# A change to a kernel

A Trainium2 kernel in raw Bass. Each change is traced through the code before it is run; then its result is given, and at the end why.

## The inputs

From the reference program:

~~~python
kernel_name = 'mk_adj_resnorm_d2_adj_r2_a6f018'
~~~

The reference program's inputs, by name, type and shape:

~~~text
x: float32 [16, 512, 128]
adj: float32 [512, 512]
L0_gnn_alpha_train: float32 [512]
L0_gnn_w: float32 [128, 128]
L0_gnn_d: float32 [128]
L0_gnn_fc_in_w: float32 [128, 128]
L0_gnn_fc_in_b: float32 [128]
L1_gnn_W1: float32 [256, 128]
L1_gnn_b1: float32 [256]
L1_gnn_g1: float32 [256]
L1_gnn_be1: float32 [256]
L1_gnn_W2: float32 [128, 256]
L1_gnn_b2: float32 [128]
L1_gnn_g2: float32 [128]
L1_gnn_be2: float32 [128]
~~~

## The kernel

This version passes the check below. Parts that the changes do not touch are left out, as marked.

~~~python
from contextlib import ExitStack
from math import comb
import concourse.bass as bass
from concourse import mybir
F32 = mybir.dt.float32
F16 = mybir.dt.float16
BF16 = mybir.dt.bfloat16
ALU = mybir.AluOpType
ACT = mybir.ActivationFunctionType
AX_X = mybir.AxisListType.X
EULER_STEPS = 8
DT = 1.0 / EULER_STEPS
EPS = 1e-5
X_SCALE = 2.0 ** 6
L_SCALE = 2.0 ** 10
C_SCALE = 2.0 ** 8
W_SCALE = 2.0 ** 8
G_SCALE = 2.0 ** 4
def resnorm_kernel(nc, x, adj, alpha, w, d, fc_w, fc_b, W1, b1, g1, be1, W2, b2, g2, be2, out):
    B, N, D = x.shape
    H = W1.shape[0]
    P = 128
    T = N // P
    HT = H // P
    GB = 4
    G = B // GB
    K3 = 3
    COEFS = EULER_STEPS + 1
    CW = D + 1
    NB = 8
    assert D == P and GB * P == N == 512 and K3 * K3 == COEFS and T == 4
    PLAN = ([("rows1", 7), ("m1_0", 1), ("wt", 0)] + [(f"m1_{t}", 1 + t) for t in range(1, T)] + [("r", 7), ("pow0", 2), ("pow1", 3)]
            + list(zip([f"m2_{t}" for t in range(T)], (0, 5, 6, 1)))
# ... lines 34 to 36 left out
               ("m3_0", 0), ("m3_1", 2), ("m3_2", 5), ("m3_3", 4), ("dinv", 6)]
            + list(zip([f"bias_{t}" for t in range(T)], (7, 3, 1, 5))))
    U = {name: n for n, (name, _) in enumerate(PLAN)}
    BANK = dict(PLAN)
    FORMER = {name: max([m for m in range(n) if PLAN[m][1] == b], default=None) for n, (name, b) in enumerate(PLAN)}
    Y_PLAN = [("p1a", 2), ("p4a", 0), ("p1b", 5), ("p4b", 7), ("p2a", 4), ("p2b", 3), ("p6a", 1), ("p7a", 6),
              ("p5a", 2), ("p6b", 5), ("p7b", 4), ("p3a", 3), ("p5b", 1), ("p3b", 6)]
    Y_READS = [("c11a", 2), ("c11b", 2), ("u2a", 1), ("u3a", 1), ("c21a", 1), ("c22a", 1), ("u2b", 1), ("u3b", 1),
               ("c21b", 1), ("c12a", 1), ("c22b", 1), ("c12b", 1)]
    Y_SPLIT = ["c11a", "c11b", "c21a", "c22a", "c21b", "c12a", "c22b", "c12b"]
    Y_LOW = {name: n + 1 - len(Y_SPLIT) for n, name in enumerate(Y_SPLIT)}
    BLOCKS = {"11": (0, 0), "12": (0, 1), "21": (1, 0), "22": (1, 1)}
    S2_ORDER = ("11", "12", "22", "21")
    S_BANK = {"c": {"11": 2, "12": 3, "22": 1, "21": 6}, "d": {"21": 0, "12": 2, "11": 5, "22": 3}}
    P_PLAN = {"c": [("p1c", 0), ("p2c", 2), ("p6c", 5), ("p7c", 4), ("p4c", 6), ("p5c", 7), ("p3c", 3)],
              "d": [("p1d", 4), ("p2d", 5), ("p6d", 6), ("p7d", 7), ("p4d", 0), ("p5d", 1), ("p3d", 2)]}
    G_PLAN = (Y_PLAN + list(zip([f"s2_{q}" for q in S2_ORDER], (0, 5, 4, 7))) + [("ec", 1)] + P_PLAN["c"]
              + P_PLAN["d"] + [("ed", 3)] + [(f"agg{b}", 4 + b) for b in range(GB)]
              + [(f"z{n}", n) for n in range(GB * HT)])
    G_READS = (Y_READS + [(f"s2_{q}", 1) for q in S2_ORDER]
               + [("p1c", 1), ("c11c", 1), ("u2c", 1), ("u3c", 1), ("c21c", 1), ("vc", 1), ("c22c", 1), ("c12c", 1)]
               + [("p1d", 1), ("c11d", 1), ("u2d", 1), ("u3d", 1), ("c21d", 1), ("vd", 1), ("c12d", 1), ("c22d", 1)]
               + [(f"agg{b}", 1) for b in range(GB)] + [(f"z{n}", 1) for n in range(GB * HT)])
    G_BANK = dict(G_PLAN)
    G_NTH = {name: n + 1 for n, (name, _) in enumerate(G_PLAN)}
    G_READ = {name: sum(k for _, k in G_READS[:n + 1]) for n, (name, _) in enumerate(G_READS)}
    PER = len(G_PLAN)
    HALF = NB // 2
    V_S = len(Y_PLAN)
    SETUP = len(PLAN) - V_S
    assert sum(k for _, k in Y_READS) == V_S and sum(k for _, k in G_READS) == PER
    LAST_IN = {k: max(n for n, (_, b) in enumerate(PLAN) if b == k) for k in range(NB)}
    S_FREED = {0: "c21a", 2: "c22a", 5: "u2b", 4: "u3b", 7: "c21b", 3: "c12a", 1: "c22b", 6: "c12b"}
    H_FREED = {0: "p1c", 2: "c11c", 5: "u2c", 4: "u3c", 6: "c21c", 7: "c22c", 1: "vc", 3: "c12c"}
    T_SCALE = 4.0
    CONSTS = 6
    STRIP = 32
    STACK = K3 * STRIP
    U_OUT = SETUP + G * PER
    U_FIN = U_OUT + B
    PAIRS = B // 2
    PLACES = NB // 2
    assert PAIRS == 2 * PLACES
    EARLY = B - GB
    TILES = B
    Z_SCALE = W_SCALE * X_SCALE
    ctx = ExitStack()
    with ctx:
        def sb(name, shape, dt=F32):
            return ctx.enter_context(nc.sbuf_tensor(name, shape, dt))
        def sem(name):
            return ctx.enter_context(nc.semaphore(name))
        banks = ctx.enter_context(nc.psum_tensor("banks", [P, NB, 512], F32))
        def room(name, cols=512):
            return banks[:, BANK[name], 0:cols]
        z_all = sb("z_all", [P, HT, B * N])
        x1_all = sb("x1_all", [P, G, 2, 2, GB, 2, D], F16)
        x1_kept = [nc.dram_tensor(f"x1_kept{g}", [P, 2 * T * GB * D], F16, kind="Internal").ap() for g in range(G)]
# ... lines 95 to 100 left out
        s2_x1 = sb("s2_x1", [P, 2, 2, GB, 2, D], F16)
# ... lines 102 to 128 left out
        agg = feats[:, 2]
# ... lines 130 to 133 left out
        QUARTER = GB * N
        def quarter(h, q):
            return z_all[:, h, q * QUARTER:(q + 1) * QUARTER]
        used = [0, 0, 0, 0]
        def place_view(n, cols):
            a = used[n]
            used[n] += cols
            assert used[n] <= QUARTER
            return quarter(*((0, 0), (1, 0), (1, 2), (0, 3))[n])[:, a:a + cols]
        def setup_view(cols):
            return place_view(next(n for n in range(3) if used[n] + cols <= QUARTER), cols)
        def early_view(cols):
            return place_view(3, cols)
# ... lines 147 to 191 left out
        h_block = {q: s01[:, 0, n] for n, q in enumerate(BLOCKS)}
        t_block = {q: s01[:, 1, n] for n, q in enumerate(BLOCKS)}
        def split_block(q, h):
            i, j = BLOCKS[q]
            return s2_flat.rearrange("p (h i j c) -> p h i j c", h=2, i=2, j=2)[:, h, i, j]
        def tile_rows(tile):
            return tile.rearrange("p (b c) -> p b c", b=2)
        def both_batches(rows):
            return rows.unsqueeze(1).broadcast_to((P, 2, 2 * D))
        def bias_block(i, k):
            return both_batches(bias[:, k, 2 * i:2 * i + 2, :].rearrange("p t d -> p (t d)"))
        def l3_block(i, j):
            return l3_sum[:, 2 * j:2 * j + 2, i * (N // 2):(i + 1) * (N // 2)]
        L3_PLACE = {3: l3_block(0, 0), 1: l3_block(1, 0), 2: l3_block(1, 1), 4: l3_block(0, 1)}
        B_SUMS = ((2, "22"), (3, "12"), (4, "21"), (1, "11"))
        B_PLACE = dict(B_SUMS)
        B_SPLIT = ("11", "21", "22")
        def x_block(i, j):
            return x_raw[:, 2 * j:2 * j + 2, 2 * i:2 * i + 2, :]
        def m_block(p, i):
            k, j = {1: (0, 0), 3: (0, 1), 2: (1, 1), 4: (1, 0)}[i]
            return m_sum[p][:, 2 * k:2 * k + 2, j * (N // 2):(j + 1) * (N // 2)]
        X_SUMS = ((1, x_block(1, 1)), (3, x_block(1, 0)), (2, x_block(0, 0)), (4, x_block(0, 1)))
        X_PLACE = dict(X_SUMS)
        X_NTH = {i: n + 1 for n, (i, _) in enumerate(X_SUMS)}
        X_ORDER = (2, 3, 1, 4)
        def halves(tile):
            return tile.rearrange("p (b n) -> p b n", b=2)
        def y_block(name, h):
            i, j, p = int(name[1]) - 1, int(name[2]) - 1, "ab".index(name[3])
            return feats[:, 1 + p, 2 * i:2 * i + 2, h, j * (N // 2):(j + 1) * (N // 2)]
# ... lines 223 to 235 left out
        bank_read = sem("bank_read")
# ... lines 237 to 285 left out
        x1_ready = sem("x1_ready")
        x1_hi = sem("x1_hi")
# ... lines 288 to 316 left out
        def _(sp):
# ... lines 318 to 330 left out
            def transpose_x():
                sp.dma_start(x_feats.rearrange("p h t b n -> p (h t b) n"),
                             x_nodes[:, :, :, :, :].rearrange("p h t b d -> p (h t b d)"),
                             transpose=True).then_inc(x_transposed, 16)
            def save_x1(g):
                sp.wait_ge(x1_lo, g * T + T)
                sp.dma_start(x1_kept[g], s2_flat).then_inc(x1_saved, 16)
# ... lines 338 to 348 left out
            sp.wait_ge(x1_saved, 16 * G)
            for g in range(G):
                sp.dma_start(x1_flat[:, g], x1_kept[g]).then_inc(x1_loaded, 16)
            for pair in range(PAIRS - 1):
                sp.wait_ge(fin_act, pair + 1)
                g, t = divmod(pair * 2, T)
                for j in range(2):
                    sp.dma_start(out_tiled[g, t + j], y_fin[:, pair % PLACES, j]).then_inc(stored[pair % PLACES], 16)
            sp.wait_ge(fin_act, PAIRS)
            sp.dma_start(out_tiled[G - 1, T - 2], y_fin[:, PLACES - 1, 0]).then_inc(last_stored, 16)
            sp.wait_ge(last_rows_ready, 1)
            sp.dma_start(out_tiled[G - 1, T - 1][:, GB // 2:GB], y_fin[:, PLACES - 1, 1, GB // 2:GB]).then_inc(last_stored, 16)
            for q in range(PLACES):
                sp.wait_ge(stored[q], 32 * (PAIRS // PLACES) - (32 if q == PLACES - 1 else 0))
            sp.wait_ge(last_stored, 16 * 3)
        LN_ORDER = ("11", "21", "12", "22")
        L3_ORDER = (2, 3, 4, 1)
        ROWS = 2 * GB
        FIN_STEPS = [(p, (0, ROWS)) for p in range(PAIRS - 2)] + [
            (PAIRS - 2, (0, GB)), (PAIRS - 2, (GB, ROWS)), (PAIRS - 1, (0, GB)), (PAIRS - 1, (GB, GB + 2)),
            (PAIRS - 1, (GB + 2, ROWS))]
        LATE_PAIRS = PAIRS - 2
        EPS_OUT = EPS * (G_SCALE * X_SCALE) ** 2
        FIN_DONE = {p: max(n for n, step in enumerate(FIN_STEPS) if step[0] == p) + 1 for p in range(PAIRS)}
        def out_place(n, b):
            k = HALF if n == TILES - 1 and b >= GB // 2 else (HALF + n) % NB
            return banks[:, k, b * D:(b + 1) * D]
        def out_banks(p):
            a = (HALF + 2 * p) % NB
            return banks[:, a:a + 2, :].rearrange("p b n -> p (b n)")
        act_order = ([f"m1_{t}" for t in range(T)] + [f"m2_{t}" for t in range(T)]
                     + [f"m2_whole_{t}" for t in range(T)] + [f"y1_{b}" for b in range(GB)] + [f"at_{t}" for t in range(T)] + ["w12"] + [f"y2_{b}" for b in range(GB)]
                     + [f"c{i}" for i in range(K3)] + ["u", "g"] + [f"m3_{t}" for t in range(T)])
        act_nth = {name: n + 1 for n, name in enumerate(act_order)}
        Y_ACT = ["p1a", "p1b"] + Y_SPLIT
        act_nth_v = {v: n + 1 for n, v in enumerate(
            Y_ACT + [f"agg{b}" for b in range(GB)] + [f"z{n}" for n in range(GB * HT)])}
        ACT_PER = len(act_nth_v)
        ACT_SETUP = len(act_order) - len(Y_ACT)
# ... lines 388 to 398 left out
            def block_sums(p):
                b11, b12, b21, b22 = (m_block(p, i) for i in (1, 3, 4, 2))
                pool.tensor_tensor(b11, b12, b11, ALU.subtract).then_inc(m_summed, 1)
                pool.wait_ge(m_summed, p * 4 + 1)
                pool.tensor_tensor(b12, b22, b12, ALU.subtract).then_inc(m_summed, 1)
                pool.wait_ge(m_summed, p * 4 + 2)
                pool.tensor_tensor(b22, b22, b11, ALU.subtract).then_inc(m_summed, 1)
                pool.wait_ge(m_summed, p * 4 + 3)
                pool.tensor_tensor(b21, b21, b22, ALU.subtract).then_inc(m_summed, 1)
# ... lines 408 to 415 left out
            def layernorm_columns(t, n):
                pool.wait_ge(ln_var, n + 1)
                pool.tensor_tensor(rstd[:, t, 0:GB], var[:, t, 0:GB], half[:, 0:GB], ALU.pow).then_inc(ln_rstd, 1)
                pool.wait_ge(ln_rstd, n + 1)
                pool.tensor_tensor(shift[:, t, 0:GB], neg_mean[:, t, 0:GB], rstd[:, t, 0:GB],
                                   ALU.mult).then_inc(ln_shift, 1)
            def x1_low(n, q, nth):
                pool.wait_ge(x1_hi, nth + 1)
                pool.tensor_tensor(split_block(q, 1), h_block[q], split_block(q, 0),
                                   ALU.subtract).then_inc(x1_lo, 1)
# ... lines 426 to 440 left out
            def block_low(blocks, q, nth):
                pool.wait_ge(b_hi, nth)
                pool.tensor_tensor(split_block(q, 1), blocks[q], split_block(q, 0), ALU.subtract).then_inc(b_lo, 1)
            def x_sums(g):
                a11, a12, a21, a22 = (X_PLACE[i] for i in (2, 4, 3, 1))
                pool.wait_ge(x_lo, g + 1)
                pool.tensor_tensor(a22, a21, a22, ALU.add).then_inc(x_summed, 1)
                pool.wait_ge(x_summed, g * 4 - 3)
                pool.tensor_tensor(a21, a11, a21, ALU.subtract).then_inc(x_summed, 1)
                pool.wait_ge(x_summed, g * 4 - 2)
                pool.tensor_tensor(a11, a22, a11, ALU.subtract).then_inc(x_summed, 1)
                pool.wait_ge(x_summed, g * 4 - 1)
                pool.tensor_tensor(a12, a12, a11, ALU.subtract).then_inc(x_summed, 1)
            def y_low(name, g):
                pool.wait_ge(act_read, g * ACT_PER + (ACT_SETUP + act_nth_v[name]))
                pool.tensor_tensor(y_block(name, 1), halves(y_sum[name]), y_block(name, 0),
                                   ALU.subtract).then_inc(y_lo, 1)
# ... lines 458 to 498 left out
        X_HALVES = (slice(0, T // 2), slice(T // 2, T))
        def carry_act(n):
            nc.scalar.activation(scratch[:, n:n + 1], half[:, 0:1], ACT.Copy)
        def carry_dve(n):
            nc.vector.memset(scratch[:, n:n + 1], 0.0)
        @block.scalar
        def _(act):
# ... lines 506 to 512 left out
            def x_high():
                for ts in X_HALVES:
                    act.activation(x_nodes[:, 0, ts], x_raw[:, ts], ACT.Copy, scale=X_SCALE).then_inc(x_hi, 1)
            def take(name, dst, scale=1.0, cols=512):
                act.wait_ge(matmuls_done, U[name] + 1)
                act.activation(dst, room(name, cols), ACT.Copy, scale=scale).then_inc(act_read, 1)
# ... lines 519 to 536 left out
            def block_sums_high(p):
                act.wait_ge(m_summed, p * 4 + 4)
                for i in range(1, 5):
                    act.activation(m_win[p][:, i - 1, 0], m_block(p, i), ACT.Copy).then_inc(m_win_hi, 1)
# ... lines 541 to 567 left out
            def group(g, first, last):
                u0 = g * PER + SETUP
                def hi_of(v, dst, scale):
                    act.wait_ge(matmuls_done, u0 + G_NTH[v])
                    act.activation(dst, banks[:, G_BANK[v], :], ACT.Copy, scale=scale).then_inc(act_read, 1)
                def x_win_high(n):
                    i = X_ORDER[n]
                    act.wait_ge(x_summed, g * 4 + (X_NTH[i] - 4))
                    act.activation(x_win[:, 0, i - 1], X_PLACE[i], ACT.Copy, scale=X_SCALE).then_inc(x_win_hi, 1)
                def p1_out(y):
                    act.wait_ge(matmuls_done, u0 + G_NTH["p1" + y])
                    act.activation(y_p1[y], banks[:, G_BANK["p1" + y], :], ACT.Copy,
                                   scale=1.0 / L_SCALE).then_inc(act_read, 1)
                def y_high(name):
                    act.wait_ge(bank_read, u0 + G_READ[name])
                    act.activation(y_block(name, 0), halves(y_sum[name]), ACT.Copy).then_inc(act_read, 1)
                if not first:
# ... lines 585 to 592 left out
                def block_high(blocks, q, ready):
                    act.wait_ge(bank_read, u0 + G_READ[ready])
                    act.activation(split_block(q, 0), blocks[q], ACT.Copy).then_inc(b_hi, 1)
                def b_win_high(places, i, nth):
                    act.wait_ge(b_summed, g * 8 + nth)
                    act.activation(b_win_flat[:, i - 1, 0], places[B_PLACE[i]], ACT.Copy).then_inc(b_win_hi, 1)
                block_high(h_block, "11", "s2_11")
                b_win_high(t_block, 2, 2)
                b_win_high(t_block, 3, 3)
                block_high(h_block, "21", "s2_21")
                b_win_high(t_block, 4, 4)
                b_win_high(t_block, 1, 1)
                block_high(h_block, "22", "s2_22")
                if first:
                    for i in L3_ORDER:
# ... lines 608 to 610 left out
                        act.wait_ge(ahat_f32, t + 1)
                        act.activation(ahat[:, 0, t, :], at_sb[:, t, :], ACT.Copy).then_inc(ahat_hi, 1)
                block_high(t_block, "11", "c11c")
                block_high(t_block, "21", "c21c")
                for i, nth in ((2, 6), (3, 7), (4, 8), (1, 5)):
                    b_win_high(h_block, i, nth)
                block_high(t_block, "22", "c12c")
                for n, q in enumerate(LN_ORDER):
                    act.wait_ge(ln_shift, g * T + (n + 1))
                    for r in range(GB):
                        row = h_block[q][:, r * D:(r + 1) * D]
                        ins = act.activation(row, row, ACT.Identity, scale=rstd[:, n, r:r + 1],
                                             bias=shift[:, n, r:r + 1])
                    ins.then_inc(x1_ready, 1)
                    act.wait_ge(x1_ready, g * T + (n + 1))
                    act.activation(split_block(q, 0), h_block[q], ACT.Copy).then_inc(x1_hi, 1)
                for b in range(GB):
                    if b == 2 and not last:
                        act.wait_ge(x_loaded, g * (16 * GB) + 32 * GB)
                        x_high()
                    hi_of(f"agg{b}", agg[:, b, 0, :], 1.0 / L_SCALE)
                for b in range(GB):
                    for h in range(HT):
                        z = f"z{b * HT + h}"
                        act.wait_ge(bank_read if last else matmuls_done, u0 + (G_READ if last else G_NTH)[z])
                        act.activation(z_all[:, h, bass.ds(g * (GB * N) + b * N, N)], banks[:, G_BANK[z], :],
                                       ACT.Copy).then_inc(act_read, 1)
                act.wait_ge(x1_saved, g * 16 + 16)
                carry_act(2)
            group(0, True, False)
            with act.Fori(1, G - 1) as g:
                group(g, False, False)
            group(G - 1, False, True)
            def relu(p, h, a, e):
                return act.activation(y_full[:, p % 2, h, a:e], z_all[:, h, p * 2 * N + a:p * 2 * N + e], ACT.Relu,
                                      scale=bnw[:, 4, h:h + 1], bias=bnw[:, 5, h:h + 1])
            def hidden(p):
                if p >= 2:
                    act.wait_ge(matmuls_done, U_OUT + 2 * (p - 2) + 2)
                for h in range(HT):
                    relu(p, h, 0, 2 * N).then_inc(y_full_ready, 2)
            def out_high(p):
                act.wait_ge(bank_read, U_OUT + 2 * p + 2)
                act.activation(o_split[:, p, 0, :], out_banks(p), ACT.Copy, scale=X_SCALE / Z_SCALE).then_inc(o_hi, 1)
# ... lines 655 to 667 left out
            def normalise(p, n):
                j, b = n // GB, n % GB
                return act.activation(y_fin[:, p % PLACES, j, b], out_place(2 * p + j, b), ACT.Copy,
                                      scale=rstd[:, p % PLACES, n:n + 1])
# ... lines 672 to 690 left out
        def _(dve):
            steps = [0]
            def step(ins):
                steps[0] += 1
                ins.then_inc(dve_step, 1)
                dve.wait_ge(dve_step, steps[0])
# ... lines 697 to 721 left out
            def lo_of(name, dst, scale=1.0, cols=512):
                dve.wait_ge(act_read, act_nth[name])
                dve.scalar_tensor_tensor(dst[1], room(name, cols), scale, dst[0], ALU.mult,
                                         ALU.subtract).then_inc(bank_read, 1)
# ... lines 726 to 772 left out
            def x_low(g):
                for n, ts in enumerate(X_HALVES):
                    dve.wait_ge(x_hi, g * 2 + (n + 1))
                    last = dve.scalar_tensor_tensor(x_nodes[:, 1, ts].rearrange("p t b d -> p (t b d)"),
                                                    x_raw[:, ts].rearrange("p t b d -> p (t b d)"), X_SCALE,
                                                    x_nodes[:, 0, ts].rearrange("p t b d -> p (t b d)"),
                                                    ALU.mult, ALU.subtract)
                last.then_inc(x_lo, 1)
            def power(t, p):
                lo_of(f"m{p + 1}_{t}", (m_pow[:, p, 0, t, :], m_pow[:, p, 1, t, :]), 1.0 / L_SCALE)
            def r_powers(n):
                dve.wait_ge(matmuls_done, U[f"pow{n}"] + 1)
                dve.tensor_copy(r_pow[:, (1 << n) * D:(2 << n) * D],
                                room(f"pow{n}", (1 << n) * D)).then_inc(bank_read, 1)
            def force(i):
                for j in range(EULER_STEPS - i):
                    last = dve.scalar_tensor_tensor(forced[:, j, 0:D], r_pow[:, (i - 1) * D:i * D], DT * comb(i + j, j),
                                                    forced[:, j, 0:D], ALU.mult, ALU.add)
                step(last)
            def y_low(name, i, b):
                lo_of(name, (feats[:, i, b, 0, :], feats[:, i, b, 1, :]), 1.0 / L_SCALE)
# ... lines 794 to 861 left out
            def bn_constants():
                for n, (gain, shift) in enumerate(((bn_in[:, 1, :], bn_in[:, 2, :]), (bn_in2[:, 1:2], bn_in2[:, 2:3]))):
                    for k, (v, scale) in enumerate(((gain, (X_SCALE, G_SCALE * Z_SCALE)[n]), (gain, X_SCALE * Z_SCALE), (shift, X_SCALE))):
                        last = dve.tensor_scalar(bn_const[:, n, k, 0:v.shape[1]], v, scale, None, ALU.mult)
                step(last)
            dve.wait_ge(m_win_lo, 4)
            def early_aggregate(parts, place):
                k = len(parts)
                for h, part in enumerate(parts):
                    last = dve.bn_aggr(bnmv[:, h, :], part[:, 0:EARLY].rearrange("p b s -> p (b s)"))
                step(last)
                dve.memset(place[..., 3:4], float(EARLY * N))
                dve.tensor_copy(place[..., 4:5], bnmv[:, 0:k, 0:1])
                step(dve.tensor_scalar(place[..., 5:6], bnmv[:, 0:k, 1:2], float(EARLY * N), None, ALU.mult))
            def aggregate(n, part):
                return dve.bn_aggr(bnmv[:, n, :], part.rearrange("p b s -> p (b s)")[:, EARLY * 6 - 3:B * 6])
            def group(g, first, last):
                u0 = g * PER + SETUP
                a0 = g * ACT_PER + ACT_SETUP
                if last:
                    dve.wait_ge(bank_read, u0)
                    early_aggregate([stats1[:, h] for h in range(HT)], stats1[:, :, EARLY - 1])
                def low(v, hi, lo, scale):
                    dve.wait_ge(act_read, a0 + act_nth_v[v])
                    dve.scalar_tensor_tensor(lo, banks[:, G_BANK[v], :], scale, hi, ALU.mult,
                                             ALU.subtract).then_inc(bank_read, 1)
                def x_win_low(n):
                    i = X_ORDER[n]
                    dve.wait_ge(x_win_hi, g * 4 + (n - 3))
                    dve.scalar_tensor_tensor(x_win[:, 1, i - 1], X_PLACE[i], X_SCALE, x_win[:, 0, i - 1], ALU.mult,
                                             ALU.subtract).then_inc(x_win_lo, 1)
                def add_product(dst, product, term, scale=1.0 / L_SCALE):
                    dve.wait_ge(matmuls_done, u0 + G_NTH[product])
                    return dve.scalar_tensor_tensor(dst, banks[:, G_BANK[product], :], scale, term, ALU.mult, ALU.add)
                def c11(y):
                    dve.wait_ge(act_read, a0 + act_nth_v["p1" + y])
                    add_product(y_sum["c11" + y], "p2" + y, y_p1[y]).then_inc(bank_read, 2)
                def u2(y):
                    add_product(y_u2[y], "p6" + y, y_p1[y]).then_inc(bank_read, 1)
                def u3(y):
                    dve.wait_ge(bank_read, u0 + G_READ["u2" + y])
                    add_product(y_u3[y], "p7" + y, y_u2[y]).then_inc(bank_read, 1)
                def c21(y):
                    dve.wait_ge(bank_read, u0 + G_READ["u3" + y])
                    add_product(y_sum["c21" + y], "p4" + y, y_u3[y]).then_inc(bank_read, 1)
                def u4_c22(p, y):
                    add_product(y_u2[y], "p5" + y, y_u2[y]).then_inc(u4_ready, 1)
                    add_product(y_sum["c22" + y], "p5" + y, y_u3[y]).then_inc(bank_read, 1)
                def c12(p, y):
                    dve.wait_ge(u4_ready, g * 2 + (p - 1))
                    add_product(y_sum["c12" + y], "p3" + y, y_u2[y]).then_inc(bank_read, 1)
                if not first:
                    for n in range(4):
# ... lines 915 to 927 left out
                def add_bias(dst, product, i, k, scale):
                    dve.wait_ge(matmuls_done, u0 + G_NTH[product])
                    return dve.scalar_tensor_tensor(tile_rows(dst), tile_rows(banks[:, G_BANK[product], :]), scale,
                                                    bias_block(i, k), ALU.mult, ALU.add)
                def b_sum(places, blocks, i, nth):
                    b, a = {1: (blocks["12"], blocks["11"]), 2: (blocks["22"], places["11"]),
                            3: (blocks["22"], blocks["12"]), 4: (blocks["21"], places["22"])}[i]
                    if i in (2, 4):
                        dve.wait_ge(b_summed, g * 8 + (nth - (1 if i == 2 else 2)))
                    dve.tensor_tensor(places[B_PLACE[i]], b, a, ALU.subtract).then_inc(b_summed, 1)
                def b_win_low(places, k):
                    for n, (i, q) in enumerate(B_SUMS):
                        dve.wait_ge(b_win_hi, g * 8 + (4 * k + n + 1))
                        dve.tensor_tensor(b_win_flat[:, i - 1, 1], places[q], b_win_flat[:, i - 1, 0],
                                          ALU.subtract).then_inc(b_win_lo, 1)
                def s2_out(q):
                    add_bias(h_block[q], "s2_" + q, BLOCKS[q][0], 2, 1.0 / (T_SCALE * C_SCALE)).then_inc(bank_read, 1)
                def read(name):
                    dve.wait_ge(bank_read, u0 + G_READ[name])
                def first_sums(blocks, y, k, scale):
                    dve.wait_ge(b_win_lo, g * 8 + (6 - 4 * k))
                    add_bias(blocks["12"], "p1" + y, 0, k, scale).then_inc(bank_read, 1)
                    read("p1" + y)
                    dve.wait_ge(b_win_lo, g * 8 + (8 - 4 * k))
                    add_product(blocks["11"], "p2" + y, blocks["12"], scale).then_inc(bank_read, 1)
                def u2_sum(blocks, y, scale):
                    add_product(blocks["12"], "p6" + y, blocks["12"], scale).then_inc(bank_read, 1)
                def u3_sum(blocks, y, k, scale):
                    read("u2" + y)
                    dve.tensor_tensor(tile_rows(blocks["22"]), tile_rows(blocks["12"]),
                                      both_batches(bias_step[:, k].rearrange("p t d -> p (t d)")),
                                      ALU.add).then_inc(u2_stepped, 1)
                    dve.wait_ge(u2_stepped, g * 2 + (2 - k))
                    add_product(blocks["22"], "p7" + y, blocks["22"], scale).then_inc(bank_read, 1)
                def c21_sum(blocks, y, scale):
                    read("u3" + y)
                    add_product(blocks["21"], "p4" + y, blocks["22"], scale).then_inc(bank_read, 1)
                def u4_sum(blocks, y, scale):
                    add_product(blocks["12"], "p5" + y, blocks["12"], scale).then_inc(u4_summed, 1)
                def c12_sum(blocks, y, k, scale):
                    dve.wait_ge(u4_summed, g * 2 + (2 - k))
                    add_product(blocks["12"], "p3" + y, blocks["12"], scale).then_inc(bank_read, 1)
                def layernorm(n, q, ready):
                    read(ready)
                    for r in range(GB):
                        final = dve.bn_stats(stats[:, n, r, :], h_block[q][:, r * D:(r + 1) * D])
                    final.then_inc(ln_stats, 1)
                    dve.wait_ge(ln_stats, g * T + (n + 1))
                    carry_dve(n)
                    for r in range(GB):
                        final = dve.bn_aggr(mv[:, n, r, :], stats[:, n, r, :])
                    final.then_inc(ln_mv, 1)
                    dve.wait_ge(ln_mv, g * T + (n + 1))
                    dve.tensor_scalar(neg_mean[:, n, 0:GB], mv[:, n, 0:GB, 0], -1.0, None, ALU.mult)
                    dve.tensor_scalar(var[:, n, 0:GB], mv[:, n, 0:GB, 1], X_SCALE ** -2, EPS,
                                      ALU.mult, ALU.add).then_inc(ln_var, 1)
# ... lines 984 to 1008 left out
                c21_sum(t_block, "c", scale)
                add_product(t_block["22"], "ec", t_block["22"], scale).then_inc(bank_read, 1)
                u4_sum(t_block, "c", scale)
                read("vc")
                add_product(t_block["22"], "p5c", t_block["22"], scale).then_inc(bank_read, 1)
                c12_sum(t_block, "c", 1, scale)
                read("c12c")
                b_sum(h_block, t_block, 1, 5)
                b_sum(h_block, t_block, 2, 6)
                b_sum(h_block, t_block, 3, 7)
                b_sum(h_block, t_block, 4, 8)
                b_win_low(h_block, 1)
                scale = 1.0 / C_SCALE
                first_sums(h_block, "d", 0, scale)
                layernorm(0, "11", "c11d")
                u2_sum(h_block, "d", scale)
                u3_sum(h_block, "d", 0, scale)
                c21_sum(h_block, "d", scale)
                layernorm(1, "21", "c21d")
                u4_sum(h_block, "d", scale)
                add_product(h_block["22"], "p5d", h_block["22"], scale).then_inc(bank_read, 1)
                c12_sum(h_block, "d", 0, scale)
                layernorm(2, "12", "c12d")
                read("vd")
                add_product(h_block["22"], "ed", h_block["22"], scale).then_inc(bank_read, 1)
                layernorm(3, "22", "c22d")
                if first:
                    bn_constants()
                for b in range(GB):
                    if b == 2 and not last:
                        x_low(g + 1)
                    low(f"agg{b}", agg[:, b, 0, :], agg[:, b, 1, :], 1.0 / L_SCALE)
                for b in range(GB):
                    for h in range(HT):
                        z = f"z{b * HT + h}"
                        if last:
                            dve.wait_ge(matmuls_done, u0 + G_NTH[z])
                        else:
                            dve.wait_ge(act_read, a0 + act_nth_v[z])
                        dve.bn_stats(stats1[:, h, g * GB + b, :], banks[:, G_BANK[z], :]).then_inc(bank_read, 1)
            group(0, True, False)
            with dve.Fori(1, G - 1) as g:
                group(g, False, False)
            group(G - 1, False, True)
            def centre_of(bn, n, bias_in):
                c2, c3 = (bnw[:, k, 0:n] for k in (2, 3))
                dve.wait_ge(bn_mv, bn)
                dve.tensor_scalar(bnw[:, 0, 0:n], bnmv[:, 0:n, 1], EPS * Z_SCALE ** 2, None, ALU.add).then_inc(bn_var, 1)
                step(dve.scalar_tensor_tensor(c2, bnmv[:, 0:n, 0], 1.0 / Z_SCALE, bias_in, ALU.mult, ALU.add))
                step(dve.tensor_tensor(c2, bias_in, c2, ALU.subtract))
                step(dve.tensor_tensor(c3, c2, bn_const[:, bn - 1, 1, 0:n], ALU.mult))
                dve.wait_ge(bn_rstd, bn)
            def offset_of(bn, h):
                return dve.scalar_tensor_tensor(bnw[:, 5, h:h + 1], bnw[:, 3, h:h + 1], bnw[:, 1, h:h + 1],
                                                bn_const[:, bn - 1, 2, h:h + 1], ALU.mult, ALU.add)
# ... lines 1064 to 1072 left out
            def out_stats(n):
                dve.wait_ge(matmuls_done, U_OUT + n + 1)
                dve.bn_stats(stats2[:, n, :], banks[:, (HALF + n) % NB, :]).then_inc(bank_read, 1)
            def out_low(p):
                dve.wait_ge(o_hi, p + 1)
                dve.scalar_tensor_tensor(o_split[:, p, 1, :], out_banks(p), X_SCALE / Z_SCALE, o_split[:, p, 0, :],
                                         ALU.mult, ALU.subtract).then_inc(o_saved, 1)
# ... lines 1080 to 1139 left out
        def _(pe):
            def free(name):
                if FORMER[name] is not None:
                    pe.wait_ge(bank_read, FORMER[name] + 1)
            def product(dst, sta, mov, first, last):
                pe.matmul(dst, sta[0], mov[0], start=first, stop=False)
                pe.matmul(dst, sta[0], mov[1], start=False, stop=False)
                return pe.matmul(dst, sta[1], mov[0], start=False, stop=last)
            def parts(f):
                return f(0), f(1)
            def warm(name, count):
                for _ in range(count):
                    pe.matmul(room(name), ident16[:], ident16[:].unsqueeze(1).broadcast_to((P, T, P)),
                              start=True, stop=True)
            def columns(name, rows, n):
                pe.transpose(room(name, n), rows[0:n, :], ident[0:n, 0:n]).then_inc(matmuls_done, 1)
            def r_powers(n):
                free(f"pow{n}")
                pe.wait_ge(bank_read, U[f"pow{n - 1}" if n else "r"] + 1)
                pe.matmul(room(f"pow{n}", (1 << n) * D), r_pow[:, ((1 << n) - 1) * D:(1 << n) * D],
                          r_pow[:, 0:(1 << n) * D], start=True, stop=True).then_inc(matmuls_done, 1)
            def power(name, m, k, p):
                return product(room(name), parts(lambda h: l_split[:, h, k, m * P:(m + 1) * P]),
                               parts(lambda h: m_pow[:, p - 1, h, k, :]), k == 0, k == T - 1)
            def y_product(name, b, p):
                free(name)
                for t in range(T):
                    mm = product(room(name), parts(lambda h: x_nodes[:, h, t, b, :]),
                                 parts(lambda h: m_pow[:, p, h, t, :]), t == 0, t == T - 1)
                mm.then_inc(matmuls_done, 1)
# ... lines 1170 to 1175 left out
            def scaled_block(m, t):
                pe.matmul(room(f"m1_{m}")[:, t * P:(t + 1) * P], adj_sb[:, t, m * P:(m + 1) * P], diag_a[:, t, :],
                          start=(t == (1 if m == 0 else 0)), stop=False)
# ... lines 1179 to 1186 left out
            for m in range(T):
# ... lines 1188 to 1190 left out
                pe.matmul(room(f"m1_{m}")[:, m * P:(m + 1) * P], l_sb[:, m, m * P:(m + 1) * P], ident[:],
                          start=False, stop=True).then_inc(matmuls_done, 1)
                if m == 0:
                    pe.wait_ge(w_loaded, 16)
                    pe.transpose(room("wt", D), w_sb, ident[:]).then_inc(matmuls_done, 1)
            for k in range(T):
# ... lines 1197 to 1204 left out
                if k == 0:
                    free("r")
                    pe.wait_ge(bank_read, U["wt"] + 1)
                    pe.matmul(room("r", D), wd_t, w_t, start=True, stop=True).then_inc(matmuls_done, 1)
                if k == 1:
                    r_powers(0)
# ... lines 1211 to 1275 left out
            for t in range(T):
# ... lines 1277 to 1279 left out
                pe.matmul(room(f"bias_{t}", K3 * D), u_rows[0:STACK, t * P:(t + 1) * P], g_rows[0:STACK, :],
                          start=True, stop=True).then_inc(matmuls_done, 1)
            def group(g, first):
                u0 = g * PER + SETUP
                def block_product(name, sta, mov):
                    dst = banks[:, G_BANK[name], :]
                    for b in range(2):
                        for k in range(2):
                            mm = product(dst[:, b * (N // 2):(b + 1) * (N // 2)], parts(lambda h: sta(h, k, b)),
                                         parts(lambda h: mov(h, k)), b == 0 and k == 0, b == 1 and k == 1)
                    mm.then_inc(matmuls_done, 1)
                def x_of(i, j):
                    return lambda h, k, b: x_nodes[:, h, 2 * j + k, 2 * i + b, :]
                def x_sum(i):
                    return lambda h, k, b: x_win[:, h, i - 1, k, b, :]
                def m_of(p, k0, j):
                    return lambda h, k: m_pow[:, p, h, 2 * k0 + k, j * (N // 2):(j + 1) * (N // 2)]
                def m_sum_of(p, i):
                    return lambda h, k: m_win[p][:, i - 1, h, k, :]
                def after(name):
                    pe.wait_ge(bank_read, u0 + G_READ[name])
                pe.wait_ge(x_lo, g + 1)
                if not first:
                    def former(n):
                        pe.wait_ge(bank_read, u0 + (n + 1 - NB))
                    pe.wait_ge(m_win_lo, 4)
                    pe.wait_ge(m_win_lo2, 4)
# ... lines 1307 to 1333 left out
                    block_product("p3b", x_sum(4), m_of(1, 1, 1))
                def s_block(q, k, b, alone):
                    i, j = BLOCKS[q]
                    for c, t in ((0, 0), (0, 1), (1, 0), (1, 1)):
                        at, n = 2 * c + t, 2 * i + t
                        for m in range(K3):
                            mm = product(banks[:, b, at * D:(at + 1) * D],
                                         parts(lambda h: feats[:, m, 2 * j + c, h, n * P:(n + 1) * P] if m else
                                               x_feats[:, h, n, 2 * j + c, :]),
                                         parts(lambda h: coef[:, m, h, k * D:(k + 1) * D]), at == 0 and m == 0,
                                         alone and at == 3 and m == K3 - 1)
                    return mm
                def free_bank(b):
                    if first:
                        pe.wait_ge(bank_read, LAST_IN[b] + 1)
                        for t in range(T):
                            if b == BANK[f"m3_{t}"]:
                                pe.wait_ge(l3_whole, t + 1)
                    else:
                        after(S_FREED[b])
                pe.wait_ge(x_transposed, g * 16 + 16)
                for q in S2_ORDER:
# ... lines 1356 to 1358 left out
                    else:
                        pe.wait_ge(y_lo, g * len(Y_SPLIT) + Y_LOW["c" + q[::-1] + "b"])
                    s_block(q, 2, G_BANK["s2_" + q], True).then_inc(matmuls_done, 1)
                if not first:
                    pe.wait_ge(y_lo, g * len(Y_SPLIT) + Y_LOW["c12b"])
# ... lines 1364 to 1368 left out
                def l3_product(name, alone, sta, mov):
                    dst = banks[:, G_BANK[name], :].rearrange("p (b t d) -> p b t d", b=2, t=2)
                    for t in range(2):
                        for k in range(2):
                            mm = product(dst[:, :, t, :], parts(lambda h: sta(h, k, t)),
                                         parts(lambda h: mov(h, k)), alone and t == 0 and k == 0, t == 1 and k == 1)
                    mm.then_inc(matmuls_done, 1)
                def l3_of(i, j):
                    return lambda h, k, t: m_pow[:, 2, h, 2 * j + k, (2 * i + t) * P:(2 * i + t + 1) * P]
                def l3_sum_of(n):
                    return lambda h, k, t: l3_win[:, n - 1, h, k, t * P:(t + 1) * P]
                def b_of(i, j):
                    return lambda h, k: s2_x1[:, h, i, 2 * j:2 * j + 2, k, :]
                def b_sum_of(n):
                    return lambda h, k: b_win[:, n - 1, h, :, k, :]
                pe.wait_ge(bank_read, u0 + G_READ["s2_11"])
                pe.wait_ge(b_lo, g * 6 + 1)
                l3_product("p1c", True, l3_of(0, 0), b_of(0, 0))
# ... lines 1387 to 1391 left out
                pe.wait_ge(b_win_lo, g * 8 + 1)
                l3_product("p6c", True, l3_sum_of(2), b_sum_of(2))
                after("s2_22")
                pe.wait_ge(b_win_lo, g * 8 + 2)
                l3_product("p7c", True, l3_sum_of(3), b_sum_of(3))
                pe.wait_ge(b_win_lo, g * 8 + 3)
                l3_product("p4c", False, l3_of(1, 1), b_sum_of(4))
                after("s2_21")
                pe.wait_ge(b_win_lo, g * 8 + 4)
                l3_product("p5c", True, l3_sum_of(1), b_sum_of(1))
                pe.wait_ge(b_lo, g * 6 + 3)
                l3_product("p3c", False, l3_sum_of(4), b_of(1, 1))
                for q in ("21", "12", "11"):
                    after(H_FREED[S_BANK["d"][q]])
                    s_block(q, 0, S_BANK["d"][q], False)
                pe.wait_ge(b_lo, g * 6 + 4)
                after(H_FREED[G_BANK["p1d"]])
                l3_product("p1d", True, l3_of(0, 0), b_of(0, 0))
                pe.wait_ge(b_lo, g * 6 + 5)
                l3_product("p2d", False, l3_of(0, 1), b_of(1, 0))
                after(H_FREED[G_BANK["p6d"]])
                pe.wait_ge(b_win_lo, g * 8 + 5)
                l3_product("p6d", True, l3_sum_of(2), b_sum_of(2))
                after(H_FREED[G_BANK["p7d"]])
                pe.wait_ge(b_win_lo, g * 8 + 6)
                l3_product("p7d", True, l3_sum_of(3), b_sum_of(3))
                pe.wait_ge(b_win_lo, g * 8 + 7)
                l3_product("p4d", False, l3_of(1, 1), b_sum_of(4))
                after(H_FREED[G_BANK["p5d"]])
                pe.wait_ge(b_win_lo, g * 8 + 8)
                l3_product("p5d", True, l3_sum_of(1), b_sum_of(1))
                pe.wait_ge(b_lo, g * 6 + 6)
                l3_product("p3d", False, l3_sum_of(4), b_of(1, 1))
                after(H_FREED[G_BANK["ed"]])
                s_block("22", 0, G_BANK["ed"], True).then_inc(matmuls_done, 1)
                pe.wait_ge(ahat_lo, T)
                for j in range(2):
                    bs = (2 * j, 2 * j + 1)
                    for i in range(2):
                        nth = g * T + (LN_ORDER.index(f"{i + 1}{j + 1}") + 1)
                        pe.wait_ge(x1_hi, nth)
                        for b in bs:
                            if i == 0:
                                after(("p1d", "c11d", "u2d", "u3d")[b])
                            for k in (2 * i, 2 * i + 1):
                                for h in range(2):
                                    pe.matmul(banks[:, G_BANK[f"agg{b}"], :], s2_x1[:, 0, i, b, k % 2, :], ahat[:, h, k, :],
                                              start=(k == 0 and h == 0), stop=False)
                        pe.wait_ge(x1_lo, nth)
                        for b in bs:
                            for k in (2 * i, 2 * i + 1):
                                mm = pe.matmul(banks[:, G_BANK[f"agg{b}"], :], s2_x1[:, 1, i, b, k % 2, :], ahat[:, 0, k, :],
                                               start=False, stop=k == T - 1)
                            if i == 1:
                                mm.then_inc(matmuls_done, 1)
                Z_FREED = ("c21d", "vd", "c12d", "c22d", "agg0", "agg1", "agg2", "agg3")
                for b in range(GB):
                    for h1 in range(HT):
                        n = b * HT + h1
                        after(Z_FREED[n])
                        after(f"agg{b}")
                        product(banks[:, G_BANK[f"z{n}"], :], parts(lambda h: w1t[:, h, h1 * P:(h1 + 1) * P]),
                                parts(lambda h: agg[:, b, h, :]), True, True).then_inc(matmuls_done, 1)
            group(0, True)
            with pe.Fori(1, G) as g:
                group(g, False)
            pe.wait_ge(bank_read, U_OUT)
            pe.wait_ge(act_read, ACT_SETUP + G * ACT_PER)
            def keep_warm(count):
                for _ in range(count):
                    pe.matmul(banks[:, NB - 1, :], ident16[:], ahat[:, 0, 0, :], start=True, stop=True)
            keep_warm(9)
            for n in range(B):
                p = n // 2
                if n % 2 == 0 and p >= PLACES:
                    pe.wait_ge(o_saved, p - PLACES + 1)
                for h in range(HT):
# ... lines 1469 to 1475 left out
            def residual(n):
                for h in range(2):
                    pe.matmul(banks[:, (HALF + n) % NB, :].rearrange("p (b d) -> p b d", b=GB), scaled_ident[:],
                              x1_all[:, n // T, h, n % T // 2, :, n % 2, :],
                              start=(h == 0), stop=False)
            def add_out(n, b, terms):
                c, at = n // T * 2 + b // 2, b % 2 * N + n % T * P
                for h, k in terms:
                    mm = pe.matmul(out_place(n, b), o_split[:, c, h, at:at + P], gain_diag[:, k, :], start=False,
                                   stop=False)
                return mm
            def shift_wide(h):
                return shift_diag[:, h, :].unsqueeze(1).broadcast_to((P, T, P))
            def add_shift_wide(n):
                for h in range(2):
                    mm = pe.matmul(banks[:, (HALF + n) % NB, :], scaled_ones[:], shift_wide(h), start=False, stop=h == 1)
                mm.then_inc(matmuls_done, 1)
            def add_shift(n):
                pe.matmul(banks[:, (HALF + n) % NB, :], scaled_ones[:], shift_rows, start=False,
                          stop=True).then_inc(matmuls_done, 1)
            def last_half(k, bs):
                cols = slice(bs[0] * D, (bs[-1] + 1) * D)
                for h in range(2):
                    pe.matmul(banks[:, k, cols].rearrange("p (b d) -> p b d", d=D), scaled_ident[:],
                              x1_all[:, G - 1, h, 1, bs[0]:bs[-1] + 1, 1, :], start=(h == 0),
                              stop=False)
                for b in bs:
                    add_out(TILES - 1, b, ALL)
                pe.matmul(banks[:, k, cols], scaled_ones[:], shift_rows[:, cols], start=False,
                          stop=True).then_inc(matmuls_done, 1)
            ALL = ((0, 0), (0, 1), (1, 0))
            pe.wait_ge(x1_loaded, 16 * G)
# ... lines 1508 to 1511 left out
            pe.wait_ge(affine_ready, 3)
            pe.matmul(banks[:, NB - 1, 0:1], ones[:], bnw[:, 5, 0:1], start=True, stop=True).then_inc(shift_summed, 1)
            pe.wait_ge(gain_ready, 1)
            for b in range(GB):
# ... lines 1516 to 1545 left out
_INS = ['x', 'adj', 'L0_gnn_alpha_train', 'L0_gnn_w', 'L0_gnn_d', 'L0_gnn_fc_in_w', 'L0_gnn_fc_in_b',
        'L1_gnn_W1', 'L1_gnn_b1', 'L1_gnn_g1', 'L1_gnn_be1', 'L1_gnn_W2', 'L1_gnn_b2', 'L1_gnn_g2', 'L1_gnn_be2']
def kernel(**inputs):
# ... lines 1549 to 1553 left out
    for name in _INS:
        a = _np.ascontiguousarray(inputs[name])
        arrays[f"in_{name}"] = a
        args.append(nc.dram_tensor(f"in_{name}", a.shape, mybir.dt.from_np(a.dtype), kind="ExternalInput").ap())
    out = nc.dram_tensor("out_0", arrays["in_x"].shape, F32, kind="ExternalOutput").ap()
# ... lines 1559 to 1562 left out
~~~

## The check

Each version is built for the chip and then run in the instruction-level simulator with its race detector on. The run must end, and the outputs must be finite and agree with the reference within bounds. A version can fail by a data race, a semaphore race, a deadlock, NaN or inf, wrong values, a read of memory that it has not written, or a refusal by the build. The simulator fills memory that was never written with NaN and refuses most reads of bytes that still belong to an earlier tile.

## Change 1, to the kernel above

~~~diff
--- before.py
+++ after.py
@@ -49,13 +49,13 @@
     S2_ORDER = ("11", "12", "22", "21")
     S_BANK = {"c": {"11": 2, "12": 3, "22": 1, "21": 6}, "d": {"21": 0, "12": 2, "11": 5, "22": 3}}
     P_PLAN = {"c": [("p1c", 0), ("p2c", 2), ("p6c", 5), ("p7c", 4), ("p4c", 6), ("p5c", 7), ("p3c", 3)],
-              "d": [("p1d", 4), ("p2d", 5), ("p6d", 6), ("p7d", 7), ("p4d", 0), ("p5d", 1), ("p3d", 2)]}
+              "d": [("p1d", 4), ("p2d", 5), ("p6d", 6), ("p7d", 7), ("p4d", 0), ("ed", 3), ("p5d", 1), ("p3d", 2)]}
     G_PLAN = (Y_PLAN + list(zip([f"s2_{q}" for q in S2_ORDER], (0, 5, 4, 7))) + [("ec", 1)] + P_PLAN["c"]
-              + P_PLAN["d"] + [("ed", 3)] + [(f"agg{b}", 4 + b) for b in range(GB)]
+              + P_PLAN["d"] + [(f"agg{b}", 4 + b) for b in range(GB)]
               + [(f"z{n}", n) for n in range(GB * HT)])
     G_READS = (Y_READS + [(f"s2_{q}", 1) for q in S2_ORDER]
                + [("p1c", 1), ("c11c", 1), ("u2c", 1), ("u3c", 1), ("c21c", 1), ("vc", 1), ("c22c", 1), ("c12c", 1)]
-               + [("p1d", 1), ("c11d", 1), ("u2d", 1), ("u3d", 1), ("c21d", 1), ("vd", 1), ("c12d", 1), ("c22d", 1)]
+               + [("p1d", 1), ("c11d", 1), ("u2d", 1), ("u3d", 1), ("c21d", 1), ("vd", 1), ("c22d", 1), ("c12d", 1)]
                + [(f"agg{b}", 1) for b in range(GB)] + [(f"z{n}", 1) for n in range(GB * HT)])
     G_BANK = dict(G_PLAN)
     G_NTH = {name: n + 1 for n, (name, _) in enumerate(G_PLAN)}
@@ -361,7 +361,7 @@
             for q in range(PLACES):
                 sp.wait_ge(stored[q], 32 * (PAIRS // PLACES) - (32 if q == PLACES - 1 else 0))
             sp.wait_ge(last_stored, 16 * 3)
-        LN_ORDER = ("11", "21", "12", "22")
+        LN_ORDER = ("11", "21", "22", "12")
         L3_ORDER = (2, 3, 4, 1)
         ROWS = 2 * GB
         FIN_STEPS = [(p, (0, ROWS)) for p in range(PAIRS - 2)] + [
@@ -1025,13 +1025,13 @@
                 u3_sum(h_block, "d", 0, scale)
                 c21_sum(h_block, "d", scale)
                 layernorm(1, "21", "c21d")
+                add_product(h_block["22"], "ed", h_block["22"], scale).then_inc(bank_read, 1)
+                read("vd")
+                add_product(h_block["22"], "p5d", h_block["22"], scale).then_inc(bank_read, 1)
+                layernorm(2, "22", "c22d")
                 u4_sum(h_block, "d", scale)
-                add_product(h_block["22"], "p5d", h_block["22"], scale).then_inc(bank_read, 1)
                 c12_sum(h_block, "d", 0, scale)
-                layernorm(2, "12", "c12d")
-                read("vd")
-                add_product(h_block["22"], "ed", h_block["22"], scale).then_inc(bank_read, 1)
-                layernorm(3, "22", "c22d")
+                layernorm(3, "12", "c12d")
                 if first:
                     bn_constants()
                 for b in range(GB):
@@ -1417,34 +1417,34 @@
                 l3_product("p7d", True, l3_sum_of(3), b_sum_of(3))
                 pe.wait_ge(b_win_lo, g * 8 + 7)
                 l3_product("p4d", False, l3_of(1, 1), b_sum_of(4))
+                after(H_FREED[G_BANK["ed"]])
+                s_block("22", 0, G_BANK["ed"], True).then_inc(matmuls_done, 1)
                 after(H_FREED[G_BANK["p5d"]])
                 pe.wait_ge(b_win_lo, g * 8 + 8)
                 l3_product("p5d", True, l3_sum_of(1), b_sum_of(1))
                 pe.wait_ge(b_lo, g * 6 + 6)
                 l3_product("p3d", False, l3_sum_of(4), b_of(1, 1))
-                after(H_FREED[G_BANK["ed"]])
-                s_block("22", 0, G_BANK["ed"], True).then_inc(matmuls_done, 1)
                 pe.wait_ge(ahat_lo, T)
                 for j in range(2):
                     bs = (2 * j, 2 * j + 1)
-                    for i in range(2):
+                    for n, i in enumerate((0, 1) if j == 0 else (1, 0)):
                         nth = g * T + (LN_ORDER.index(f"{i + 1}{j + 1}") + 1)
                         pe.wait_ge(x1_hi, nth)
                         for b in bs:
-                            if i == 0:
+                            if n == 0:
                                 after(("p1d", "c11d", "u2d", "u3d")[b])
                             for k in (2 * i, 2 * i + 1):
                                 for h in range(2):
                                     pe.matmul(banks[:, G_BANK[f"agg{b}"], :], s2_x1[:, 0, i, b, k % 2, :], ahat[:, h, k, :],
-                                              start=(k == 0 and h == 0), stop=False)
+                                              start=(n == 0 and k == 2 * i and h == 0), stop=False)
                         pe.wait_ge(x1_lo, nth)
                         for b in bs:
                             for k in (2 * i, 2 * i + 1):
                                 mm = pe.matmul(banks[:, G_BANK[f"agg{b}"], :], s2_x1[:, 1, i, b, k % 2, :], ahat[:, 0, k, :],
-                                               start=False, stop=k == T - 1)
-                            if i == 1:
+                                               start=False, stop=n == 1 and k == 2 * i + 1)
+                            if n == 1:
                                 mm.then_inc(matmuls_done, 1)
-                Z_FREED = ("c21d", "vd", "c12d", "c22d", "agg0", "agg1", "agg2", "agg3")
+                Z_FREED = ("c21d", "c22d", "c12d", "vd", "agg0", "agg1", "agg2", "agg3")
                 for b in range(GB):
                     for h1 in range(HT):
                         n = b * HT + h1
~~~

### Trace

1. The hunks in order.
   - Plans: `ed` (bank 3) moves in `P_PLAN["d"]` to between `p4d` and `p5d`. `G_READS` swaps `c12d` and `c22d`. This touches `matmuls_done` and `bank_read` counts.
   - `LN_ORDER` becomes 11, 21, 22, 12. It indexes `ln_*`, `x1_ready`, `x1_hi` and `x1_lo`.
   - Vector queue: after `layernorm(1, "21", "c21d")` come `ed`, `p5d`, `layernorm(2, "22", "c22d")`, then `u4_sum`, `c12_sum` and `layernorm(3, "12", "c12d")`.
   - Tensor queue: the `ed` product is issued before `p5d`; the agg loop for j=1 takes i=1 first; start/stop flags are rewritten; `Z_FREED` is permuted.

2. Does the tensor engine's increment order match `G_PLAN`? It issues `p1d`, `p2d`, `p6d`, `p7d`, `p4d`, `ed`, `p5d`, `p3d`, each with one increment, then agg0 to agg3. `P_PLAN["d"]` now lists exactly that. `PER` is unchanged, since `ed` only moved.

3. Do the Vector increments match `G_READS`? They are `p1d`, `c11d`, u2, u3, `c21d`; sixth, the `ed` add, named `vd`; seventh, the `p5d` add, named `c22d`; eighth, the `p3d` add in `c12_sum`, named `c12d`. `u4_sum` increments `u4_summed` only. The list reads vd, c22d, c12d, so the names fit.

4. Can the earlier `ed` hang? It waits `after(H_FREED[3])`, which is `c12c`. `p6d` on the same queue already waited `b_win_lo` at g*8+5, and Vector reaches that `b_win_low` only after `read("c12c")`. The count is therefore already there. Its feature operands served the s2 blocks earlier; slot 2 of `feats` (`agg`) is overwritten by ACT only after the agg matmuls, which count after `ed`. No cycle appears.

5. Is the arithmetic on `h_block["22"]` intact? After u3, `c21_sum` uses it as a term, and `layernorm(1, ...)` starts with `read("c21d")`. Then `ed` is added, `read("vd")` orders the in-place sum, and `p5d` is added. The old order was `p5d` then `ed`, so the sum is the same up to rounding. `u4_sum` adds `p5d` to `h_block["12"]`, and `c12_sum` waits `u4_summed` before adding `p3d`. Both are correct.

6. Is bank 1 overwritten while `u4_sum` still reads it? `Z_FREED[1]` is `c22d`, which fires before `u4_sum` runs. However, z1 also executes `after("agg0")`, a later Vector count than `c12d`, and `c12_sum` had waited for `u4_summed`. The line `after(f"agg{b}")` closes this. Bank 3 (z3) waits `vd`, which is the `ed` read; bank 2 waits `c12d`, the `p3d` read; bank 0 waits `c21d`.

7. Agg flags. For j=0, i runs 0, 1: start falls at k=0,h=0 and stop at k=3. For j=1, i runs 1, 0: start falls at n=0,k=2,h=0 and stop at n=1,k=1. Each of banks 4 to 7 gets one start, on its first matmul, which is what the Trainium skill's PSUM page asks of an accumulation group. The bank-free waits sit under `n == 0`, so banks 6 and 7 are guarded by u2d and u3d before the first write. `nth` is 1, 2, 3, 4 in issue order. Increments come at n==1, agg0 to agg3 in order.

8. What else does normalising block 22 earlier write? ACT's loop at n=2 now has q="22". It waits `ln_shift` at g*T+3, rewrites `h_block["22"]` in place, then runs `act.activation(split_block(q, 0), h_block[q], ACT.Copy)`. With `BLOCKS["22"]` = (1,1), `split_block("22", 0)` is h=0, i=1, j=1 of `s2_flat`. In `s2_x1` of shape [P, 2, 2, GB, 2, D] that is `s2_x1[:, 0, 1, 2:4, :, :]`.

9. Who reads those bytes last beforehand? `l3_product("p3d", False, l3_sum_of(4), b_of(1, 1))`, where `b_of(1,1)` is `s2_x1[:, h, 1, 2:4, k, :]` for h=0 and 1. These are the same bytes, holding the split of `t_block["22"]`. Question: is the ACT write ordered after `p3d` finishes?

10. Follow ACT's chain backwards for group 0. `ln_shift` ≥ 3 comes from Pool's `layernorm_columns`, which waits `ln_var` 3. Vector makes that inside `layernorm(2, "22", "c22d")`, which begins with `read("c22d")`. The `c22d` increment follows a wait on `matmuls_done` at `G_NTH["p5d"]`. `p5d` is issued just before `p3d`, so its count says nothing about `p3d`. The first Vector wait on `G_NTH["p3d"]` is in `c12_sum`, now after `layernorm(2, ...)` in program order.

11. Does another edge supply the order? ACT's waits before this write include `block_high` on `c12c`, the `b_win_high` sums, `ln_shift` and `x1_ready`; none follows `p3d`. The tensor queue's own order helps only its later agg reads, not ACT's write. The wait before `p3d`, `b_lo` at g*6+6, orders the old Pool write before the read, not the read before the new write. Semaphores are the only order between engines, as the Trainium skill's overview page says.

12. The former order did have it: "12" was third with `c12d`, which needed `p3d`, and "22" came fourth, after that. The other blocks stay safe: split 11 is rewritten after `c11d`, past `p1d`; split 21 after `c21d`, past `p2d`; split 12 is not an operand of any d product.

13. Pool's low half, `x1_low`, writes `split_block("22", 1)` after `x1_hi` 3, and `p3d` reads h=1 as well, so the same question arises there. Pool's group body is left out; the printed `layernorm_columns` and `x1_low` hold no wait on `p3d`. Middle groups and the last repeat the pattern with g-shifted counts.

14. Weighing: counts, banks, flags and sums are consistent, and no deadlock shows. The uncovered item is the write-after-read on `s2_x1[:, 0, 1, 2:4]` between the tensor engine's `p3d` and ACT's write of the normalised block 22. In time, `p3d` would probably finish before the normalisation does, so values might well be right, yet no printed semaphore orders the pair. The forecast is a data race in SBUF, first met in group 0.

Verdict before the run: it fails with a data race (chance of passing: 8 in 100).

### Result

The version failed with a data race.

~~~text
RaceCondition: Single-core race (core 0)
WRITE(s2_x1) without proper synchronization with prior op READ(s2_x1) which is PE instruction #874, but this WRITE is only synchronized with PE instructions through #865.
Prior Instruction I-3545 :  PE Matmult out=[dt.float32@banks_set+1152:[[4096, 128], [256, 2], [1, 128]]] in=[dt.float16@s2_x1_set+1536:[[4096, 128], [256, 2], [1, 128]], dt.float16@x1_all_set+3712:[[16384, 128], [1, 128]]] start_tensor_calc=False stop_tensor_calc=False tile_size=(128, 128) tile_position=(0, 0) 
Current Instruction I-652 : ACT Activation wait:S[x1_ready]>=3 out=[dt.float16@s2_x1_set+1536:[[4096, 128], [1, 512]]] in=[dt.float32@s01_set+1536:[[4096, 128], [1, 512]], 0, 1, 0] func=ActivationFunctionType.Copy  update:S[x1_hi]++1
~~~

## Trying a fix

Steps 9 to 11 found this fault. ACT's I-652, waiting only `x1_ready` >= 3, overwrites `s2_x1` at 1536; PE's I-3545 (#874), in bank 2 at 1152, is a `p3d` read of the same bytes. Synchronisation through #865 fits the end of `p5d`.

~~~diff
--- before.py
+++ after.py
@@ -623,4 +623,6 @@
                                              bias=shift[:, n, r:r + 1])
                     ins.then_inc(x1_ready, 1)
+                    if q == "22":
+                        act.wait_ge(matmuls_done, u0 + G_NTH["p3d"])
                     act.wait_ge(x1_ready, g * T + (n + 1))
                     act.activation(split_block(q, 0), h_block[q], ACT.Copy).then_inc(x1_hi, 1)
~~~

ACT's high write of block 22 now follows the last `p3d` matmul, and `x1_low` inherits that order through `x1_hi`. The count is the one `c12_sum` already uses. `p3d` needs splits issued earlier on ACT and precedes the tensor queue's waits for normalised blocks, so no cycle shows. The order 22 before 12 stays. The remaining risk is a left-out Pool or sync line that relies on the former order. Chance of passing: 86 in 100.

The patched version passed the check.

The patch cures the fault: the pass, in the simulator and not on a chip, confirms that ACT's high write now follows `p3d`. The order 22 before 12 stays. Only the overlap of the split of block 22 with `p3d` is given up, since the in-place normalisation stands before the wait. No printed line shows another place to mend.

## Why change 1 failed

The deciding rule is a write-after-read between two engines: the Trainium skill's overview has engines synchronise only through semaphores, and a count reaches only the work up to its own increment. Before the change, Vector's wait for `p3d` inside `c12_sum` came ahead of the normalisation of block 22 and covered both halves of its split. On a chip the hazard is real (not run).

The trace in hindsight. The forecast was right, by the right cause. Steps 8 to 11 decided it, and they hold: step 9 names the shared bytes, step 10 shows that `c22d` reaches only `p5d`, and step 11 finds no other edge among the printed waits.

The failing run settles the doubt over left-out lines on the ACT path, since the message reports a missing order there. Pool's write of the h=1 half, in step 13, is not named by the message. In the patched version it waits `pool.wait_ge(x1_hi, nth + 1)`, which then follows `p3d`. Step 13 also leaned on an unseen Pool body and said so. Step 14's guess about timing was not tested.

To carry over. When a change lets the writer of a reused buffer start earlier, list for that buffer the last reads of the old contents on every other engine, and check that the writer's semaphore chain reaches them, not merely the work issued before them.
